# A change to a kernel

A Trainium2 kernel in raw Bass. Each change is traced through the code before it is run; then its result is given, and at the end why.

## The inputs

From the reference program:

~~~python
kernel_name = 'mk_metaformer_d1_conv_nhwc128_r4_08b6ea'
~~~

The reference program's inputs, by name, type and shape:

~~~text
x: float32 [1, 128, 128, 32]
L0_conv_Z_mask_row: float32 [1, 128, 128]
L0_conv_ln1_w: float32 [32]
L0_conv_ln1_b: float32 [32]
L0_conv_lrp_w: float32 [64, 32]
L0_conv_lrp_b: float32 [64]
L0_conv_gate_w: float32 [64, 32]
L0_conv_gate_b: float32 [64]
L0_conv_og_w: float32 [32, 32]
L0_conv_og_b: float32 [32]
L0_conv_ln2_w: float32 [32]
L0_conv_ln2_b: float32 [32]
L0_conv_op_w: float32 [32, 32]
L0_conv_out_bias: float32 [32]
L0_ffn_router_w: float32 [32, 8]
L0_ffn_router_b: float32 [8]
L0_ffn_expert_w: float32 [8, 32, 32]
L0_ffn_expert_b: float32 [8, 32]
~~~

## The kernel

This version passes the check below. Parts that the changes do not touch are left out, as marked.

~~~python
from contextlib import ExitStack
import concourse.bass as bass
from concourse import mybir
P = 128
N = 128
C = 32
E = 8
R = P // C
F1 = 4 * C
G = 8
JG = N // G
W = JG * C
# ... lines 13 to 24 stand in the diff
ACT = mybir.ActivationFunctionType
F32 = mybir.dt.float32
# ... lines 27 to 43 stand in the diff
        def sb(name, width, dt=F32):
            return ctx.enter_context(nc.sbuf_tensor(name, [P, width], dt))
        def sem(name):
            return ctx.enter_context(nc.semaphore(name))
        def grid(ap, inner=C):
            return ap.rearrange("p (j c) -> p j c", c=inner)
        ps = ctx.enter_context(nc.psum_tensor("ps", [P, 8, 512], F32))
        xk = sb("xk", N * C)
        xi = sb("xi", N * C)
# ... lines 53 to 78 stand in the diff
        tk = [sb(f"tk{n}", N * E) for n in range(3)]
        pair = sb("pair", 4 * N)
        w3 = sb("w3", N * C, BF16)
        w3F = sb("w3F", N * N // R, BF16)
        wcopy = sb("wcopy", 3 * W)
        rootT = [sb(f"rootT{h}", W) for h in range(2)]
        rootF = [sb(f"rootF{h}", W) for h in range(2)]
        stdF = [sb(f"stdF{h}", W) for h in range(2)]
        logitF = [sb(f"logitF{h}", W) for h in range(2)]
        root5 = sb("root5", N)
        warm_root = sb("warm_root", 1)
        def ecp(name):
            a, w = ecol[name]
            return early_sb[:, a:a + w]
# ... lines 93 to 120 stand in the diff
        s_lr = sem("lr_ready")
        s_tri = sem("tri_bank_ready")
        s_trs = sem("tri_stored")
        s_trd = sem("tri_stored_by_vector")
        s_clear = sem("padding_cleared")
# ... lines 126 to 133 left out
        s_t4 = sem("tri_transposed")
        s_f4 = sem("triF_ready")
# ... lines 136 to 182 left out
        def xrep(g, r, groups=1):
            at = r % 2 * HG * W + g % HG * W
# ... lines 185 to 188 left out
        def col(tile, g):
            return tile[:, g * W:(g + 1) * W]
        def square_home(g):
            return col(gates, g % 4)
        def x1_square_home(g):
            return col(ring, g) if g < HG else col(gates, g % HG)
        def by_chunk(tile, inner):
            return tile.rearrange("p (q g x) -> p g q x", q=CH, g=HG, x=C)[:, :, :, 0:inner]
# ... lines 197 to 207 left out
        def ring_bank(job):
            return ps[:, RING.index(job) % 4, :]
        def turn_bank(g):
            return ring_bank(("t", g)) if g < HG else ps[:, HELD + g % HG, :]
        def ring_wait(eng, job):
# ... lines 213 to 216 left out
            if kind == "t":
                if n in BY_VECTOR:
                    eng.wait_ge(s_f4v, BY_VECTOR.index(n) + 1)
                else:
                    eng.wait_ge(s_f4, copied_by_scalar(n))
# ... lines 222 to 224 left out
            eng.wait_ge(done, n + 1)
        def copied_by_scalar(g):
            return sum(n <= g and n not in BY_VECTOR for n in range(G))
        def triF_ready(eng, g):
            if g in BY_VECTOR:
                eng.wait_ge(s_f4v, BY_VECTOR.index(g) + 1)
            else:
                eng.wait_ge(s_f4, copied_by_scalar(g))
# ... lines 233 to 291 stand in the diff
                    to = xrep(2 * p, r, groups=2)
                    for e in range(R):
                        sp.dma_start(to[C * e:C * e + C, :],
                                     triF[C * r:C * r + C, 2 * p * W:(2 * p + 2) * W]).then_inc(s_xr[p][r], 16)
                if p % 2 == 0:
                    continue
                sp.wait_ge(s_sf, p // 2 + 1)
                for q in (p - 1, p):
                    for r in range(R):
                        sp.wait_ge(s_xr[q][r], 16 * R)
                        for g in (2 * q, 2 * q + 1):
                            row = g % HG * C + E * r
                            sp.dma_start(xrep(g, r)[0:P:C, :], stdF[p // 2][row:row + R, :]).then_inc(s_xd[q], 16)
            for g in range(G):
                sp.wait_ge(s_yf, g + 1)
                sp.dma_start(out[:, g * W:(g + 1) * W], col(xi, g)).then_inc(s_out, 16)
            sp.wait_ge(s_out, 16 * G)
        @block.gpsimd
        def _(pool):
# ... lines 311 to 343 stand in the diff
                pool.tensor_tensor(grid(square_home(g)), grid(col(tri, g)),
                                   nmean[:, g * JG:(g + 1) * JG].unsqueeze(2).broadcast_to([P, JG, C]),
# ... lines 346 to 351 stand in the diff
                pool.wait_ge(s_resp, g + 1)
                pool.tensor_tensor(col(xi, g), col(xi, g), col(xk, g), ALU.add).then_inc(s_x1, 1)
            pool.wait_ge(s_trs, 4)
# ... lines 355 to 361 stand in the diff
                centred4(g)
            residual(2)
            residual(3)
            closed(0)
# ... lines 366 to 370 left out
            def rank(n, at):
                v = grid(tk[at][:, n * HN * E:(n + 1) * HN * E], E)
                pool.wait_ge(s_cand[n], at // 2 + 1)
                pool.tensor_tensor(v, v, lcp("prio").unsqueeze(1).broadcast_to([P, HN, E]),
                                   ALU.mult).then_inc(s_rank[n], 1)
# ... lines 376 to 381 left out
            def product(g, *numbers):
                for n in numbers:
# ... lines 384 to 390 left out
                    pool.tensor_tensor(prod(g % 2, n), wcopy[:, a * W:(a + 1) * W], xrep(g, token_of(n)),
                                       ALU.mult).then_inc(s_pp, 1)
# ... lines 393 to 395 left out
            product(2, *POOL_N[0:2])
            rank(1, 2)
            product(2, POOL_N[2])
            second_weighed(1)
            product(3, *POOL_N)
            for g in range(4, G):
# ... lines 402 to 447 stand in the diff
                               ps[:, b, :].rearrange("p (c j) -> p j c", c=4), ACT.Copy).then_inc(s_trs, 1)
# ... lines 449 to 458 stand in the diff
            def out_gate(g):
                act.wait_ge(s_g, g + 1)
                act.activation(col(xk, g), ring_bank(("g", g)), ACT.Sigmoid, bias=lcp("og_b")).then_inc(s_gs, 1)
            def tri_std(h):
                act.wait_ge(s_tvar, HG * (h + 1))
                act.activation(std[:, h * HN:(h + 1) * HN], ssum[:, h * HN:(h + 1) * HN], ACT.Sqrt,
                               bias=eps[:, :], scale=1.0 / C).then_inc(s_tstd, 1)
            def root_copy(h):
                act.wait_ge(s_rt, h + 1)
                act.activation(rootF[h][:, :], ring_bank(("root", h)), ACT.Copy).then_inc(s_rf, 1)
# ... lines 469 to 477 left out
            def logit_copy(h):
                act.wait_ge(s_l, h + 1)
                act.activation(logitF[h][:, :], ring_bank(("logit", h)), ACT.Copy).then_inc(s_lf, 1)
            def logit_turn_copy(h):
                act.wait_ge(s_lt, h + 1)
                act.activation(by_group(logit[:, h * HN * E:(h + 1) * HN * E], C),
                               by_chunk(ring_bank(("turn", h)), C), ACT.Copy).then_inc(s_lg, 1)
            def probabilities(n):
                lo, hi = n * HN, (n + 1) * HN
                act.wait_ge(s_diff[n], 1)
                act.activation(pair[:, 2 * N + lo:2 * N + hi], pair[:, N + lo:N + hi], ACT.Sigmoid)\
                   .then_inc(s_prob[n], 1)
                act.activation(pair[:, 3 * N + lo:3 * N + hi], pair[:, N + lo:N + hi], ACT.Sigmoid,
# ... lines 491 to 497 stand in the diff
                act.wait_ge(s_wt, g + 1)
                act.activation(col(w3F, g), ring_bank(("w", g))[:, 0:W // 2].bitcast(BF16),
                               ACT.Copy).then_inc(s_wf, 1)
            def weights_copy(g, a):
                act.wait_ge(s_wb, 8 * g + (POOL_N[a] + 1))
                wait(act, s_pp, len(POOL_N) * g + (a + 1 - len(POOL_N)))
                act.activation(wcopy[:, a * W:(a + 1) * W], ps[:, HELD + POOL_N[a] % 4, :], ACT.Copy)\
# ... lines 505 to 574 left out
        @block.tensor
        def _(pe):
            def keep_warm(bank, count):
                for _ in range(count):
# ... lines 579 to 630 stand in the diff
                if g < HG:
                    ring_wait(pe, ("t", g))
                for q in range(CH):
                    t = pe.transpose(turn_bank(g)[:, q * P:(q + 1) * P],
                                     tri[:, g * W + q * P:g * W + (q + 1) * P], ident)
                t.then_inc(s_t4, 1)
            def out_gate(g):
                triF_ready(pe, g)
                ring_wait(pe, ("g", g))
                pe.matmul(ring_bank(("g", g)), lcp("w4")[:, 0:P], col(triF, g), start=True, stop=True).then_inc(s_g, 1)
            def turn_root(h):
                pe.wait_ge(s_rpad, h + 1)
                ring_wait(pe, ("root", h))
# ... lines 644 to 647 left out
            def slot_rows(g):
                return slice(C * g, C * g + C)
# ... lines 650 to 660 left out
            def update(g):
                pe.wait_ge(s_ts, g + 1)
                ring_wait(pe, ("u", g))
                pe.matmul(ring_bank(("u", g)), w4U[:, :], col(tri, g), start=True, stop=True).then_inc(s_u, 1)
            def centre_x1(g):
# ... lines 666 to 668 left out
                    pe.wait_ge(s_x1, sum(n <= g and n not in CLOSED_BY_VECTOR for n in range(G)))
                ring_wait(pe, ("z", g))
                pe.matmul(ring_bank(("z", g)), centre, col(xi, g), start=True, stop=True).then_inc(s_z, 1)
            def variance(h):
# ... lines 673 to 679 stand in the diff
                ring_wait(pe, ("std", h))
                for q in range(CH):
                    t = pe.transpose(ring_bank(("std", h))[:, q * P:(q + 1) * P], stdF[h][:, q * P:(q + 1) * P], ident)
                t.then_inc(s_st, 1)
            def logits(h):
                pe.wait_ge(s_zf, HG * (h + 1))
# ... lines 686 to 695 left out
            def turn_logits(h):
                pe.wait_ge(s_lf, h + 1)
                ring_wait(pe, ("turn", h))
                for q in range(CH):
                    t = pe.transpose(ring_bank(("turn", h))[:, q * P:(q + 1) * P], logitF[h][:, q * P:(q + 1) * P],
                                     ident)
                t.then_inc(s_lt, 1)
            def turn_weights(g):
                pe.wait_ge(s_part[g // HG], PARTS)
                ring_wait(pe, ("w", g))
                for q in range(CH):
                    n = g * CH + q
                    t = pe.transpose(ring_bank(("w", g))[:, q * P // 2:(q + 1) * P // 2].bitcast(BF16),
                                     w3[:, n * P:(n + 1) * P], ident_b[:, :])
                t.then_inc(s_wt, 1)
            pe.wait_ge(s_trs, 4)
            pe.wait_ge(s_trd, 4)
            turn_tri(0)
            turn_tri(1)
            out_gate(0)
            turn_tri(2)
            turn_tri(3)
            out_gate(1)
            for g in range(4, G):
# ... lines 720 to 722 left out
            ring_wait(pe, ("root", 0))
# ... lines 724 to 810 left out
        def _(dve):
            steps = [0]
            def link(ins):
                steps[0] += 1
                ins.then_inc(s_dve, 1)
                dve.wait_ge(s_dve, steps[0])
            last = [0, 0]
            def after(n):
                dve.wait_ge(s_dve, last[n])
            def mark(n, ins):
                steps[0] += 1
                ins.then_inc(s_dve, 1)
# ... lines 823 to 915 stand in the diff
            dve.tensor_copy(w4U[:, :], ps[:, 3, 0:P]).then_inc(s_w4, 1)
            dve.tensor_copy(selb[:, :], lcp("sel"))
            dve.tensor_copy(ident_b[:, :], ident).then_inc(s_w4, 1)
            for b in range(1, 8, 2):
                dve.wait_ge(s_tri, b + 1)
                dve.tensor_copy(grid(tri[:, :])[:, :, 4 * b:4 * b + 4],
                                ps[:, b, :].rearrange("p (c j) -> p j c", c=4)).then_inc(s_trd, 1)
            def half_of(stat, n):
                return stat[:, n * HN:(n + 1) * HN]
            def tri_sum(g):
                dve.tensor_reduce(ssum[:, g * JG:(g + 1) * JG], grid(col(tri, g)), AX_X, ALU.add).then_inc(s_tsum, 1)
            def tri_mean(p):
                dve.wait_ge(s_tsum, 2 * p + 2)
                at = slice(2 * p * JG, (2 * p + 2) * JG)
                dve.tensor_scalar(nmean[:, at], ssum[:, at], -1.0 / C, None, ALU.mult).then_inc(s_tmean, 1)
            def triF_copy(g):
                dve.wait_ge(s_t4, g + 1)
                dve.tensor_copy(col(triF, g), turn_bank(g)).then_inc(s_f4v, 1)
            def tri_squares(g):
                dve.wait_ge(s_tsq, g + 1)
# ... lines 936 to 942 stand in the diff
                dve.wait_ge(s_rb, g // HG + 1)
                triF_ready(dve, g)
                dve.tensor_tensor(col(tri, g), ps[:, HELD + g % HG, :], col(triF, g), ALU.mult).then_inc(s_ts, 1)
            def gated_update(g):
                dve.wait_ge(s_u, g + 1)
                dve.wait_ge(s_gs, g + 1)
                dve.scalar_tensor_tensor(out=col(xk, g), in0=ring_bank(("u", g)), scalar=cb[:, 0:1],
                                         in1=col(xk, g), op0=ALU.add, op1=ALU.mult).then_inc(s_ug, 1)
            def closed(g):
                dve.wait_ge(s_ug, g + 1)
                dve.wait_ge(s_resp, g + 1)
                dve.tensor_tensor(col(xi, g), col(xi, g), col(xk, g), ALU.add).then_inc(s_x1v, 1)
            def x1_root(h):
                dve.wait_ge(s_st, h + 1)
                dve.reciprocal(by_group(half_of(root5, h), R), by_chunk(ring_bank(("std", h)), C)[:, :, :, 0:C:E]).then_inc(s_r5, 1)
            dve.wait_ge(s_trs, 4)
            dve.wait_ge(s_trd, 4)
            tri_sum(0)
            tri_sum(1)
            tri_mean(0)
            triF_copy(1)
            tri_sum(2)
            tri_sum(3)
            tri_mean(1)
            triF_copy(3)
# ... lines 968 to 1001 left out
            first, rest, second = tk
# ... lines 1003 to 1059 left out
            def product(g, *numbers):
# ... lines 1061 to 1129 left out
_OUT = ((1, N, N, C), "float32")
def kernel(**inputs):
# ... lines 1132 to 1137 left out
    def blocks(m):
        out = _np.zeros((R, m.shape[0], R, m.shape[1]), f32)
        for r in range(R):
            out[r, :, r, :] = m
        return out.reshape(R * m.shape[0], R * m.shape[1])
    def rows(v, times=1):
        return _np.tile(v, times)[None, :].repeat(P, axis=0)
    def column(v):
        return _np.tile(v, R)[:, None]
    ident = _np.eye(P, dtype=f32)
    centre = blocks(_np.eye(C, dtype=f32) - _np.full((C, C), 1.0 / C, f32))
    sel = _np.zeros((R, C // E, E, 2, R, R, C), f32)
# ... lines 1150 to 1152 left out
    sel = sel.reshape(P, 2 * R * P)
    slot = _np.zeros((R, C, R, C), f32)
    slot_mean = _np.zeros((R, C, C), f32)
# ... lines 1156 to 1158 left out
    slot, slot_mean = slot.reshape(P, P), slot_mean.reshape(P, C)
    slot_bias = _np.zeros((R, C, R, R, E), f32)
    for g in range(R):
        for r in range(R):
            slot_bias[g, E * r, g, r, :] = a["router_b"]
    slot_bias = slot_bias.reshape(P, R * R * E)
    against_first = _np.eye(C, dtype=f32)
# ... lines 1166 to 1176 stand in the diff
        "expert": a["expert_w"].reshape(2, R * C, C).transpose(1, 0, 2).reshape(P, 2 * C),
        "expert_b": _np.concatenate([a["expert_b"].reshape(2, R, 1, C), _np.zeros((2, R, C - 1, C), f32)], axis=2)
# ... lines 1179 to 1194 stand in the diff
            for n, v in arrays.items()]
    out = nc.dram_tensor("out_0", (N, N * C), _mybir.dt.from_np(_np.dtype(_OUT[1])), kind="ExternalOutput").ap()
# ... lines 1197 to 1200 stand in the diff
~~~

## The check

Each version is built for the chip and then run in the instruction-level simulator with its race detector on. The run must end, and the outputs must be finite and agree with the reference within bounds. A version can fail by a data race, a semaphore race, a deadlock, NaN or inf, wrong values, a read of memory that it has not written, or a refusal by the build. The simulator fills memory that was never written with NaN and refuses most reads of bytes that still belong to an earlier tile. The race detector takes semaphore waits and drains, with what follows from them, as order. Queue order serves between TensorE's matmuls and transposes, except in the row-tile case below; on another engine it does not order a compute instruction's write after an earlier compute instruction's read, whatever the distance. It also counts as data races, when nothing orders them, two engines on one PSUM bank and 32-partition quadrant, reads included; two matmuls from different row tiles of one tiling mode into one bank and quadrant; and two Pool instructions in which different Q7 cores both read or both write the same 16 partitions, the cores being counted from each operand's start partition. A wait on an engine's compute instruction covers its earlier compute instructions. Most reads of SBUF or PSUM bytes last written under another tensor's name are refused, padding included.

## Change 1, to the kernel above

~~~diff
--- before.py
+++ after.py
@@ -13,12 +13,8 @@
 CH = JG // R
 PARTS = 3
 HG = G // 2
-WARM = 11
+WARM = 9
 STAY_WARM = 12
-PIECES = [(0, 1), (1, 1), (2, 1), (3, 1), (4, 2), (6, 2)]
-ROOTED = 4
-GUESS = 0x5F3759DF - (1 << 22) - (1 << 31)
-ITERATIONS = 3
 LN_C_EPS = 1e-6
 LN_EPS = 1e-5
 ALU = mybir.AluOpType
@@ -27,17 +23,21 @@
 BF16 = mybir.dt.bfloat16
 I32 = mybir.dt.int32
 AX_X = mybir.AxisListType.X
-EARLY = [("w1", R * F1), ("b1", F1), ("ln1_w", 1), ("ln1_b", 1), ("centre", P), ("mean", P), ("ident", P)]
+HEAD = [("centre", P), ("z_scale", 1), ("z_bias", 1)]
+NORM = [("ident", P), ("slot_mean", C), ("slot_first", P)]
+EARLY = [("w1", R * F1), ("b1", R * F1), ("ln1_w", 1), ("ln1_b", 1), ("against_first", P), ("first", P)]
 LATE = [("mask", N), ("w4", R * 2 * C), ("router", R * E), ("expert", 2 * C), ("expert_b", 2 * C),
-        ("ln2_w", 1), ("ln2_b", 1), ("og_b", 1), ("out_b", 1), ("sel", 2 * R * P), ("slot", P), ("slot_mean", C),
-        ("slot_bias", HG * C), ("against_first", P), ("prio", E)]
+        ("ln2_w", 1), ("ln2_b", 1), ("og_b", 1), ("out_b", 1), ("sel", 2 * R * P), ("slot", P),
+        ("slot_bias", HG * C), ("prio", E)]
 def columns(parts):
     at, out = 0, {}
     for name, width in parts:
         out[name] = (at, width)
         at += width
     return out, at
-def bass_metaformer(nc, x_k, x_F, early, late, out):
+def bass_metaformer(nc, x_F, head, norm, early, late, out):
+    hcol, HW = columns(HEAD)
+    ncol, NW = columns(NORM)
     ecol, EW = columns(EARLY)
     lcol, LW = columns(LATE)
     with ExitStack() as ctx:
@@ -53,26 +53,27 @@
         lr = sb("lr", 2 * C * N)
         tri = sb("tri", N * C)
         triF = sb("triF", N * C)
+        head_sb = sb("head_sb", HW)
+        norm_sb = sb("norm_sb", NW)
         early_sb = sb("early_sb", EW)
         late_sb = sb("late_sb", LW)
         work = sb("work", 8 * W)
         ring = work[:, 0:4 * W]
         gates = work[:, 4 * W:8 * W]
-        ering = ring[:, 0:2 * W]
-        fring = ring[:, 2 * W:4 * W]
         prod1 = sb("prod1", 8 * W)
-        stats = sb("stats", 4 * N)
-        nmean, ssum, std, rstd = (stats[:, n * N:(n + 1) * N] for n in range(4))
+        stats = sb("stats", 3 * N)
+        nmean, ssum, std = (stats[:, n * N:(n + 1) * N] for n in range(3))
         ones_b = sb("ones_b", P, BF16)
         warm = sb("warm", W, BF16)
-        lnb = sb("lnb", P)
-        w1in = sb("w1in", R * F1)
+        lnb = lr[:, R * F1:R * F1 + P]
+        w1in = lr[:, 0:R * F1]
         wexp = sb("wexp", 2 * C)
         w1 = sb("w1m", R * F1)
         w4U = sb("w4U", P)
         w4in = sb("w4in", P)
         cb = sb("cb", 1)
         eps = sb("eps", 1)
+        eps1 = sb("eps1", 1)
         selb = sb("selb", 2 * R * P, BF16)
         ident_b = sb("ident_b", P, BF16)
         logit = sb("logit", N * E)
@@ -93,28 +94,37 @@
         def lcp(name):
             a, w = lcol[name]
             return late_sb[:, a:a + w]
-        ident = ecp("ident")
+        def hcp(name):
+            a, w = hcol[name]
+            return head_sb[:, a:a + w]
+        def ncp(name):
+            a, w = ncol[name]
+            return norm_sb[:, a:a + w]
+        ident = ncp("ident")
         mask = lcp("mask")
-        centre = ecp("centre")
+        centre = hcp("centre")
+        s_head = sem("head_loaded")
+        s_norm = sem("norm_constants_loaded")
         s_early = sem("early_loaded")
         s_late = sem("late_loaded")
-        s_xk = [sem(f"xk_loaded{n}") for n in range(len(PIECES))]
-        s_xi = sem("xi_loaded")
+        s_x = [sem(f"x_loaded{g}") for g in range(G)]
         s_ones = sem("ones_ready")
         s_p2 = sem("second_norm_parameters_ready")
         s_dve = sem("dve_step")
-        s_mean = sem("sums_ready")
-        s_sum = sem("sum_ready")
-        s_cent = [sem(f"centred{n}") for n in range(len(PIECES))]
-        s_sq = sem("squares_ready")
-        s_var = sem("variance_ready")
-        s_std = sem("std_ready")
+        s_az = sem("x_centred")
+        s_asq = sem("x_squares_ready")
+        s_azc = sem("x_centred_copied")
+        s_av = sem("x_variance_ready")
+        s_as = sem("x_std_ready")
+        s_ast = sem("x_std_transposed")
+        s_arp = sem("x_root_ready")
+        s_art = sem("x_root_transposed")
+        s_arf = sem("x_root_F_ready")
+        s_arb = sem("x_root_spread")
+        s_xn = sem("x_normalised")
         s_lnb = sem("shift_ready")
         s_brow = sem("bias_row_ready")
         s_w1 = sem("w1_ready")
-        s_xs = sem("scaled_ready")
-        s_tp = sem("transposed")
-        s_xT = sem("xT_ready")
         s_proj = sem("projected")
         s_gate = sem("gate_ready")
         s_gm = sem("masked_gate_ready")
@@ -233,59 +243,28 @@
         def wait(eng, semaphore, value):
             if not isinstance(value, int) or value > 0:
                 eng.wait_ge(semaphore, value)
-        def groups(eng, body):
-            body(0, 0)
-            body(1, 1)
-            with eng.Fori(1, G // 2) as turn:
-                body(turn * 2, 0)
-                body(turn * 2 + 1, 1)
-        def ahead(eng, first, then):
-            first(0, 0)
-            first(1, 1)
-            then(0, 0)
-            first(2, 0)
-            then(1, 1)
-            with eng.Fori(1, G // 2 - 1) as turn:
-                first(turn * 2 + 1, 1)
-                then(turn * 2, 0)
-                first(turn * 2 + 2, 0)
-                then(turn * 2 + 1, 1)
-            first(G - 1, 1)
-            then(G - 2, 0)
-            then(G - 1, 1)
-        def between(eng, start, before, first, after):
-            start()
-            with eng.Fori(1, G // 2 - 1) as turn:
-                for n in range(2):
-                    before(turn * 2 + n, n)
-                    first(turn * 2 + (n + 1), 1 - n)
-                    after(turn * 2 + n, n)
-            before(G - 2, 0)
-            first(G - 1, 1)
-            after(G - 2, 0)
-            before(G - 1, 1)
-            after(G - 1, 1)
         HN = N // 2
-        def piece(tile, n, inner=1):
-            g, count = PIECES[n]
-            return tile[:, g * JG * inner:(g + count) * JG * inner]
-        def squares(n):
-            return piece(triF, n, C)
-        def per_token(tile, n):
-            return piece(tile, n).unsqueeze(2).broadcast_to([P, PIECES[n][1] * JG, C])
-        def half(slot, p):
-            b = 4 * slot + 2 * p
-            return ps[:, b:b + 2, :].rearrange("p b (r f) -> p f (b r)", f=F1)
-        def gates_half(slot, p):
-            return grid(gates[:, (2 * slot + p) * W:(2 * slot + p + 1) * W], 8)
+        def unit_bank(u):
+            return 2 * (u % 4)
+        def unit_out(u):
+            b = unit_bank(u)
+            return ps[:, b:b + 2, :].rearrange("p q (r f) -> p f (q r)", f=F1)
+        def unit_gates(u):
+            return grid(gates[:, u % 4 * W:(u % 4 + 1) * W], 8)
+        def first_tokens(u):
+            return slice(8 * u, 8 * u + 8)
+        VAR_BANK, STD_BANK, ROOT_BANK, W1_BANK = 4, 5, 6, 7
+        def spread_bank(g):
+            return g
         @block.sync
         def _(sp):
-            for n in range(len(PIECES)):
-                sp.dma_start(piece(xk, n, C), piece(x_k, n, C)).then_inc(s_xk[n], 16)
-                if n == 0:
-                    sp.dma_start(early_sb[:, :], early).then_inc(s_early, 16)
+            sp.dma_start(head_sb[:, :], head).then_inc(s_head, 16)
+            for g in range(G):
+                sp.dma_start(col(xi, g), col(x_F, g)).then_inc(s_x[g], 16)
+                if g == 2:
+                    sp.dma_start(norm_sb[:, :], norm).then_inc(s_norm, 16)
+            sp.dma_start(early_sb[:, :], early).then_inc(s_early, 16)
             sp.dma_start(late_sb[:, :], late).then_inc(s_late, 16)
-            sp.dma_start(xi[:, :], x_F).then_inc(s_xi, 16)
             for p in range(G // 2):
                 sp.wait_ge(s_zf, 2 * p + 2)
                 for r in range(R):
@@ -311,33 +290,22 @@
             pool.memset(ones_b[:, :], 1.0).then_inc(s_ones, 1)
             pool.memset(warm[:, :], 1.0).then_inc(s_ones, 1)
             pool.memset(eps[:, :], LN_EPS).then_inc(s_ones, 1)
-            pool.memset(rootT[0][:, :], 0.0).then_inc(s_clear, 1)
-            pool.memset(rootT[1][:, :], 0.0).then_inc(s_clear, 1)
-            def centred(n):
-                pool.wait_ge(s_mean, n)
-                v = grid(piece(xk, n, C))
-                pool.tensor_tensor(v, v, per_token(nmean, n), ALU.add).then_inc(s_cent[n], 1)
-            def masked(g, slot, p):
-                pool.wait_ge(s_gate, 2 * g + (p + 1))
-                v = gates_half(slot, p)
-                m = mask[:, bass.ds(g * JG + 8 * p, 8)].unsqueeze(1).broadcast_to([P, 2 * C, 8])
-                pool.tensor_tensor(v, v, m, ALU.mult).then_inc(s_gm, 1)
-            centred(1)
-            centred(2)
-            centred(3)
+            pool.memset(eps1[:, :], LN_C_EPS * LN_EPS).then_inc(s_ones, 1)
+            for h in range(2):
+                pool.memset(rootT[h][:, :], 0.0).then_inc(s_clear, 1)
+            for h in range(2):
+                pool.wait_ge(s_clear, h + 1)
+                pool.memset(grid(rootT[h][:, :])[:, :, R:R + 1], 1.0).then_inc(s_clear, 1)
+            pool.memset(w3[:, :], 0.0).then_inc(s_clear, 1)
             pool.wait_ge(s_late, 16)
-            masked(0, 0, 0)
-            centred(4)
-            masked(0, 0, 1)
-            masked(1, 1, 0)
-            centred(5)
-            masked(1, 1, 1)
             pool.tensor_scalar(w4in[:, :], lcp("w4")[:, P:2 * P], lcp("ln2_w"), None, ALU.mult).then_inc(s_p2, 1)
-            pool.memset(w3[:, :], 0.0).then_inc(s_clear, 1)
-            with pool.Fori(1, G // 2) as turn:
-                for n in range(2):
-                    for p in range(2):
-                        masked(turn * 2 + n, n, p)
+            def masked(u):
+                pool.wait_ge(s_gate, u + 1)
+                pool.tensor_tensor(unit_gates(u), unit_gates(u),
+                                   mask[:, first_tokens(u)].unsqueeze(1).broadcast_to([P, 2 * C, 8]),
+                                   ALU.mult).then_inc(s_gm, 1)
+            for u in range(2 * G):
+                masked(u)
             def centred4(g):
                 pool.wait_ge(s_tmean, g // 2 + 1)
                 wait(pool, s_tvar, g - 3)
@@ -346,6 +314,7 @@
                                    ALU.add).then_inc(s_cen, 1)
             def residual(g):
                 triF_ready(pool, g)
+                pool.wait_ge(s_x[g], 16)
                 pool.tensor_tensor(col(xi, g), col(xi, g), col(triF, g), ALU.add).then_inc(s_resp, 1)
             def closed(g):
                 pool.wait_ge(s_ug, g + 1)
@@ -355,7 +324,6 @@
             pool.wait_ge(s_trd, 4)
             for g in range(4):
                 centred4(g)
-            pool.wait_ge(s_xi, 16)
             residual(0)
             residual(1)
             for g in range(4, G):
@@ -402,46 +370,39 @@
                 product(g, *POOL_N)
         @block.scalar
         def _(act):
-            def square_piece(n):
-                act.wait_ge(s_cent[n], 1)
-                act.activation(squares(n), piece(xk, n, C), ACT.Square).then_inc(s_sq, 1)
-            def root_piece(n):
-                act.wait_ge(s_var, n + 1)
-                act.activation(piece(std, n), piece(ssum, n), ACT.Sqrt).then_inc(s_std, 1)
-            def evacuate(g, slot):
-                act.wait_ge(s_tp, g + 1)
-                act.activation(fring[:, slot * W:(slot + 1) * W], ps[:, 4 * slot, :], ACT.Copy, bias=1.0)\
-                   .then_inc(s_xT, 1)
-            act.wait_ge(s_ones, 1)
-            act.activation(pair[:, 0:1], ones_b[:, 0:1], ACT.Sqrt)
-            square_piece(0)
+            def load_roots():
+                act.activation(warm_root[:, :], eps[:, :], ACT.Sqrt)
+            def load_gates():
+                act.activation(warm_root[:, :], eps[:, :], ACT.Sigmoid)
+            def x_square(g):
+                act.wait_ge(s_az, g + 1)
+                act.activation(col(triF, g), ps[:, g % 4, :], ACT.Square).then_inc(s_asq, 1)
+            def x_std(h):
+                act.wait_ge(s_av, h + 1)
+                act.activation(stdF[h][:, :], ps[:, VAR_BANK, :], ACT.Sqrt, bias=eps1[:, :],
+                               scale=1.0 + LN_EPS).then_inc(s_as, 1)
+            def x_root_copy(h):
+                act.wait_ge(s_art, h + 1)
+                act.activation(rootF[h][:, :], ps[:, ROOT_BANK, :], ACT.Copy).then_inc(s_arf, 1)
+            def gate(u):
+                act.wait_ge(s_proj, u + 1)
+                act.activation(unit_gates(u), unit_out(u)[:, 0:2 * C, :], ACT.Sigmoid).then_inc(s_gate, 1)
+            act.wait_ge(s_ones, 4)
+            load_roots()
+            for g in range(6):
+                x_square(g)
+            x_std(0)
+            x_square(6)
+            x_square(7)
             act.wait_ge(s_early, 16)
             act.activation(w1in[:, :], ecp("w1"), ACT.Identity, scale=ecp("ln1_w")).then_inc(s_lnb, 1)
-            act.activation(lnb[:, :], ecp("mean"), ACT.Identity, scale=ecp("ln1_b")).then_inc(s_lnb, 1)
-            root_piece(0)
-            square_piece(1)
-            evacuate(0, 0)
-            square_piece(2)
-            root_piece(1)
-            square_piece(3)
-            root_piece(2)
-            def gate(p):
-                def body(g, slot):
-                    act.wait_ge(s_proj, 2 * g + (p + 1))
-                    act.activation(gates_half(slot, p), half(slot, p)[:, 0:2 * C, :],
-                                   ACT.Sigmoid).then_inc(s_gate, 1)
-                return body
-            def start():
-                evacuate(1, 1)
-                root_piece(3)
-                gate(0)(0, 0)
-                gate(1)(0, 0)
-                gate(0)(1, 1)
-                evacuate(2, 0)
-                square_piece(4)
-                gate(1)(1, 1)
-                square_piece(5)
-            between(act, start, gate(0), evacuate, gate(1))
+            act.activation(lnb[:, :], ecp("first"), ACT.Identity, scale=ecp("ln1_b")).then_inc(s_lnb, 1)
+            x_root_copy(0)
+            x_std(1)
+            load_gates()
+            x_root_copy(1)
+            for u in range(2 * G):
+                gate(u)
             for b in range(0, 8, 2):
                 act.wait_ge(s_tri, b + 1)
                 act.activation(grid(tri[:, :])[:, :, 4 * b:4 * b + 4],
@@ -449,10 +410,6 @@
             def triF_copy(g):
                 act.wait_ge(s_t4, g + 1)
                 act.activation(col(triF, g), turn_bank(g), ACT.Copy).then_inc(s_f4, 1)
-            def load_roots():
-                act.activation(warm_root[:, :], eps[:, :], ACT.Sqrt)
-            def load_gates():
-                act.activation(warm_root[:, :], eps[:, :], ACT.Sigmoid)
             def square4(g):
                 act.wait_ge(s_cen, g + 1)
                 act.activation(square_home(g), square_home(g), ACT.Square).then_inc(s_tsq, 1)
@@ -491,7 +448,7 @@
                                scale=-1.0).then_inc(s_prob[n], 1)
             def round_part(n, part):
                 act.wait_ge(s_rem[n], part + 1)
-                act.wait_ge(s_clear, 3)
+                act.wait_ge(s_clear, 5)
                 act.activation(w3part(n, part), grid(tk[0][:, n * HN * E:(n + 1) * HN * E], E),
                                ACT.Copy).then_inc(s_part[n], 1)
             def w3_copy(g):
@@ -579,52 +536,91 @@
                     pe.matmul(ps[:, bank, :], ones_b[:, :], warm[:, :], start=True, stop=True)
             pe.wait_ge(s_ones, 2)
             keep_warm(6, WARM)
-            pe.wait_ge(s_lnb, 2)
-            pe.matmul(ps[:, 7, :], lnb[:, :], ecp("w1"), start=True, stop=False)
-            pe.matmul(ps[:, 7, :], centre, w1in[:, :], start=False, stop=True).then_inc(s_brow, 1)
-            def turn_x(g, slot):
-                pe.wait_ge(s_xs, g + 1)
-                wait(pe, s_lr, 2 * g - 3)
+            def centre_x(g):
+                if g == 0:
+                    pe.wait_ge(s_head, 16)
+                pe.wait_ge(s_x[g], 16)
+                if g >= 4:
+                    pe.wait_ge(s_azc, g - 3)
+                pe.matmul(ps[:, g % 4, :], centre, col(xi, g), start=True, stop=True).then_inc(s_az, 1)
+            def x_variance(h):
+                if h == 0:
+                    pe.wait_ge(s_norm, 16)
+                else:
+                    pe.wait_ge(s_as, 1)
+                pe.wait_ge(s_asq, HG * (h + 1))
+                for g in range(HG):
+                    m = pe.matmul(ps[C * g:C * g + C, VAR_BANK, :], ncp("slot_mean"), col(triF, HG * h + g),
+                                  start=True, stop=True)
+                m.then_inc(s_av, 1)
+            def x_turn_std(h):
+                pe.wait_ge(s_as, h + 1)
+                wait(pe, s_arp, h)
                 for q in range(CH):
-                    t = pe.transpose(ps[:, 4 * slot, q * P:(q + 1) * P],
-                                     ering[:, slot * W + q * P:slot * W + (q + 1) * P], ident)
-                t.then_inc(s_tp, 1)
-            def project(p):
-                def body(g, slot):
-                    if p == 0:
-                        pe.wait_ge(s_xT, g + 1)
-                    else:
-                        wait(pe, s_lr, 2 * g - 2)
-                    for q in range(2 * p, 2 * p + 2):
-                        for b in range(2):
-                            rows = slice(P // 2 * b, P // 2 * (b + 1))
-                            m = pe.matmul(ps[:, 4 * slot + 2 * p + b, q % 2 * 2 * F1:(q % 2 + 1) * 2 * F1],
-                                          fring[rows, slot * W + q * P:slot * W + (q + 1) * P],
-                                          w1[rows, 2 * F1 * b:2 * F1 * (b + 1)], start=True, stop=True)
-                    m.then_inc(s_proj, 1)
-                return body
-            def start():
-                turn_x(0, 0)
-                pe.wait_ge(s_w1, 1)
-                project(0)(0, 0)
-                turn_x(1, 1)
-                project(1)(0, 0)
-                project(0)(1, 1)
-                project(1)(1, 1)
-                turn_x(2, 0)
-            between(pe, start, project(0), turn_x, project(1))
+                    t = pe.transpose(ps[:, STD_BANK, q * P:(q + 1) * P], stdF[h][:, q * P:(q + 1) * P], ident)
+                t.then_inc(s_ast, 1)
+            def x_turn_root(h):
+                pe.wait_ge(s_arp, h + 1)
+                wait(pe, s_arf, h)
+                for q in range(CH):
+                    t = pe.transpose(ps[:, ROOT_BANK, q * P:(q + 1) * P], rootT[h][:, q * P:(q + 1) * P], ident)
+                t.then_inc(s_art, 1)
+            def x_spread(h):
+                pe.wait_ge(s_arf, h + 1)
+                if h == 0:
+                    pe.wait_ge(s_azc, G)
+                else:
+                    pe.wait_ge(s_w1, 1)
+                for g in range(HG):
+                    rows = slice(C * g, C * g + C)
+                    m = pe.matmul(ps[:, spread_bank(HG * h + g), :], ncp("slot_first")[rows, :], rootF[h][rows, :],
+                                  start=True, stop=True)
+                m.then_inc(s_arb, 1)
+            def first_weights():
+                pe.wait_ge(s_lnb, 2)
+                pe.matmul(ps[:, W1_BANK, :], ecp("against_first"), w1in[:, :], start=True, stop=False)
+                pe.matmul(ps[:, W1_BANK, :], lnb[:, :], ecp("w1"), start=False, stop=True).then_inc(s_brow, 1)
+            def project(u):
+                if u < 4:
+                    pe.wait_ge(s_xn, 2 * u + 2)
+                else:
+                    pe.wait_ge(s_lr, u - 3)
+                g, p = u // 2, u % 2
+                for q, b in ((0, 0), (1, 1), (1, 0), (0, 1)):
+                    rows = slice(P // 2 * b, P // 2 * (b + 1))
+                    at = g * W + (2 * p + q) * P
+                    m = pe.matmul(ps[:, unit_bank(u) + q, 2 * F1 * b:2 * F1 * (b + 1)], xk[rows, at:at + P],
+                                  w1[rows, 2 * F1 * b:2 * F1 * (b + 1)], start=True, stop=True)
+                m.then_inc(s_proj, 1)
+            for g in range(6):
+                centre_x(g)
+            x_variance(0)
+            centre_x(6)
+            centre_x(7)
+            x_turn_std(0)
+            first_weights()
+            x_turn_root(0)
+            x_variance(1)
+            x_spread(0)
+            x_turn_std(1)
+            pe.wait_ge(s_w1, 1)
+            x_turn_root(1)
+            project(0)
+            x_spread(1)
+            for u in range(1, 2 * G):
+                project(u)
             pe.wait_ge(s_p2, 1)
             pe.wait_ge(s_lr, 2 * G - 2)
             for to, left, right in ((ps[:, 3, 0:P], centre, w4in[:, :]),
                                     (ps[:, 3, P:P + 1], lcp("w4")[:, P:2 * P], lcp("ln2_b")),
-                                    (ps[:, 2, 0:2 * C], lcp("against_first"), lcp("expert"))):
+                                    (ps[:, 2, 0:2 * C], ecp("against_first"), lcp("expert"))):
                 pe.matmul(to, left, right, start=True, stop=True).then_inc(s_brow, 1)
             pe.wait_ge(s_lr, 2 * G)
             for c in range(C):
                 if c == 8:
                     pe.wait_ge(s_w4, 1)
-                m = pe.matmul(ps[:, c // 4, (c % 4) * N:(c % 4 + 1) * N], lr[:, c * N:(c + 1) * N],
-                              lr[:, (C + c) * N:(C + c + 1) * N], start=True, stop=True)
+                m = pe.matmul(ps[:, c // 4, (c % 4) * N:(c % 4 + 1) * N], lr[:, (C + c) * N:(C + c + 1) * N],
+                              lr[:, c * N:(c + 1) * N], start=True, stop=True)
                 if c % 4 == 3:
                     m.then_inc(s_tri, 1)
             def turn_tri(g):
@@ -673,7 +669,7 @@
                 pe.wait_ge(s_q5, HG * (h + 1))
                 ring_wait(pe, ("var", h))
                 for g in range(HG):
-                    m = pe.matmul(ring_bank(("var", h))[slot_rows(g), :], lcp("slot_mean"), x1_square_home(HG * h + g),
+                    m = pe.matmul(ring_bank(("var", h))[slot_rows(g), :], ncp("slot_mean"), x1_square_home(HG * h + g),
                                   start=True, stop=True)
                 m.then_inc(s_v5, 1)
             def turn_std(h):
@@ -823,93 +819,36 @@
                 last[n] = steps[0]
             def over(small, n, inner):
                 return small.unsqueeze(2).broadcast_to([P, n, inner])
-            def sum_piece(n):
-                dve.wait_ge(s_xk[n], 16)
-                link(dve.tensor_reduce(piece(ssum, n), grid(piece(xk, n, C)), AX_X, ALU.add))
-                if n == 0:
-                    v = grid(piece(xk, 0, C))
-                    dve.scalar_tensor_tensor(out=v, in0=per_token(ssum, 0), scalar=-1.0 / C, in1=v,
-                                             op0=ALU.mult, op1=ALU.add).then_inc(s_cent[0], 1)
-                else:
-                    dve.tensor_scalar(piece(nmean, n), piece(ssum, n), -1.0 / C, None, ALU.mult).then_inc(s_mean, 1)
-            def sum_squares(n):
-                dve.wait_ge(s_sq, n + 1)
-                dve.tensor_reduce(piece(ssum, n), grid(squares(n)), AX_X, ALU.add).then_inc(s_sum, 1)
-                dve.wait_ge(s_sum, n + 1)
-                part = 1.0 if n < ROOTED else 0.5
-                m = dve.tensor_scalar(piece(ssum, n), piece(ssum, n), part * (1.0 + LN_EPS) / C,
-                                      part * LN_C_EPS * LN_EPS, ALU.mult, ALU.add)
-                if n < ROOTED:
-                    m.then_inc(s_var, 1)
-                else:
-                    link(m)
-                    guess(piece(rstd, n), piece(ssum, n))
-            def normalise_piece(n):
-                dve.wait_ge(s_std, n + 1)
-                link(dve.reciprocal(piece(rstd, n), piece(std, n)))
-            def guess(root, halved):
-                link(dve.tensor_scalar(root.bitcast(I32), halved.bitcast(I32), -0.5, float(GUESS), ALU.mult, ALU.add))
-            def refine(root, halved, temp):
-                link(dve.tensor_tensor(temp, root, root, ALU.mult))
-                link(dve.tensor_tensor(temp, temp, halved, ALU.mult))
-                link(dve.scalar_tensor_tensor(out=root, in0=temp, scalar=-1.5, in1=root, op0=ALU.add, op1=ALU.mult))
-            def refine_piece(n):
-                refine(piece(rstd, n), piece(ssum, n), piece(std, n))
-            def scaled(g, slot):
-                wait(dve, s_tp, g - 1)
-                dve.tensor_tensor(grid(ering[:, slot * W:(slot + 1) * W]), grid(xk[:, :])[:, bass.ds(g * JG, JG), :],
-                                  over(rstd[:, bass.ds(g * JG, JG)], JG, C), ALU.mult).then_inc(s_xs, 1)
-            def gated_part(g, slot, p):
-                dve.wait_ge(s_gm, 2 * g + (p + 1))
-                dve.tensor_tensor(grid(lr[:, :], N)[:, :, bass.ds(g * JG + 8 * p, 8)],
-                                  half(slot, p)[:, 2 * C:4 * C, :], gates_half(slot, p),
-                                  ALU.mult).then_inc(s_lr, 1)
-            def gated(g, slot):
-                gated_part(g, slot, 0)
-                gated_part(g, slot, 1)
-            def start():
-                sum_piece(0)
-                sum_squares(0)
-                sum_piece(1)
-                normalise_piece(0)
-                scaled(0, 0)
-                sum_piece(2)
-                dve.wait_ge(s_brow, 1)
-                dve.scalar_tensor_tensor(out=w1[:, :].rearrange("p (r f) -> p r f", f=F1),
-                                         in0=ecp("b1").unsqueeze(1).broadcast_to([P, R, F1]), scalar=1.0 / (P // 2),
-                                         in1=ps[:, 7, :].rearrange("p (r f) -> p r f", f=F1),
-                                         op0=ALU.mult, op1=ALU.add).then_inc(s_w1, 1)
-                sum_squares(1)
-                sum_piece(3)
-                normalise_piece(1)
-                scaled(1, 1)
-                sum_squares(2)
-                sum_squares(3)
-                sum_piece(4)
-                normalise_piece(2)
-                scaled(2, 0)
-                sum_piece(5)
-                normalise_piece(3)
-                gated_part(0, 0, 0)
-                scaled(3, 1)
-                gated_part(0, 0, 1)
-                sum_squares(4)
-                gated_part(1, 1, 0)
-                for _ in range(ITERATIONS):
-                    refine_piece(4)
-                scaled(4, 0)
-                gated_part(1, 1, 1)
-                sum_squares(5)
-                gated(2, 0)
-                scaled(5, 1)
-                for _ in range(ITERATIONS):
-                    refine_piece(5)
-                gated(3, 1)
-            start()
-            for g in range(4, G):
-                if g + 2 < G:
-                    scaled(g + 2, g % 2)
-                gated(g, g % 2)
+            def z_copied(g):
+                if g == 0:
+                    dve.wait_ge(s_head, 16)
+                dve.wait_ge(s_asq, g + 1)
+                dve.tensor_scalar(col(xk, g), ps[:, g % 4, :], hcp("z_scale"), hcp("z_bias"), ALU.mult,
+                                  ALU.add).then_inc(s_azc, 1)
+            def x_root(h):
+                dve.wait_ge(s_clear, 4)
+                dve.wait_ge(s_ast, h + 1)
+                dve.reciprocal(by_chunk(rootT[h][:, :], R),
+                               by_chunk(ps[:, STD_BANK, :], C)[:, :, :, 0:C:E]).then_inc(s_arp, 1)
+            def normalised(g):
+                dve.wait_ge(s_arb, g // HG + 1)
+                dve.wait_ge(s_azc, g + 1)
+                dve.tensor_tensor(col(xk, g), ps[:, spread_bank(g), :], col(xk, g), ALU.mult).then_inc(s_xn, 1)
+            def gated(u):
+                dve.wait_ge(s_gm, u + 1)
+                dve.tensor_tensor(grid(lr[:, :], N)[:, :, first_tokens(u)], unit_out(u)[:, 2 * C:4 * C, :],
+                                  unit_gates(u), ALU.mult).then_inc(s_lr, 1)
+            for g in range(G):
+                z_copied(g)
+            x_root(0)
+            dve.wait_ge(s_brow, 1)
+            dve.tensor_tensor(w1[:, :], ps[:, W1_BANK, :], ecp("b1"), ALU.add).then_inc(s_w1, 1)
+            normalised(0)
+            x_root(1)
+            for g in range(1, G):
+                normalised(g)
+            for u in range(2 * G):
+                gated(u)
             dve.wait_ge(s_brow, 4)
             dve.tensor_tensor(wexp[:, :], ps[:, 2, 0:2 * C], lcp("expert_b"), ALU.add)
             dve.tensor_tensor(cb[:, :], ps[:, 3, P:P + 1], lcp("out_b"), ALU.add)
@@ -936,7 +875,7 @@
                 dve.tensor_reduce(ssum[:, g * JG:(g + 1) * JG], grid(square_home(g)), AX_X, ALU.add)\
                    .then_inc(s_tvar, 1)
             def tri_root(h):
-                dve.wait_ge(s_clear, 2)
+                dve.wait_ge(s_clear, 4)
                 dve.wait_ge(s_tstd, h + 1)
                 dve.reciprocal(by_chunk(rootT[h][:, :], R), by_group(half_of(std, h), R)).then_inc(s_rpad, 1)
             def tri_scaled(g):
@@ -1166,11 +1105,20 @@
     against_first[0, :] = -1.0
     against_first[:, 0] = 0.0
     prio = rows(_np.arange(E, 0, -1).astype(f32))
+    first = _np.zeros((C, C), f32)
+    first[:, 0] = 1.0
+    head_row = (_np.arange(P) % C == 0).astype(f32)[:, None]
+    slot_first = slot.copy().reshape(R, C, R, C)
+    slot_first[:, :, :, 0] = 0.0
+    slot_first[:, R, :, 0] = 1.0
+    w1 = _np.concatenate([a["gate_w"].T, a["lrp_w"].T], axis=1)
+    b1 = _np.zeros((C, F1), f32)
+    b1[0] = _np.concatenate([a["gate_b"], a["lrp_b"]])
     fields = {
-        "w1": blocks(_np.concatenate([a["gate_w"].T, a["lrp_w"].T], axis=1)),
-        "b1": rows(_np.concatenate([a["gate_b"], a["lrp_b"]])),
-        "ln1_w": column(a["ln1_w"]), "ln1_b": column(a["ln1_b"]), "ident": ident,
-        "centre": centre, "mean": blocks(_np.full((C, C), 1.0 / C, f32)),
+        "centre": centre, "z_scale": 1.0 - head_row, "z_bias": head_row,
+        "ident": ident, "slot_mean": slot_mean, "slot_first": slot_first.reshape(P, P),
+        "w1": blocks(w1), "b1": blocks(b1), "ln1_w": column(a["ln1_w"]), "ln1_b": column(a["ln1_b"]),
+        "against_first": blocks(against_first), "first": blocks(first),
         "mask": a["Z_mask_row"][0].T,
         "w4": _np.concatenate([blocks(a["og_w"].T), blocks(a["op_w"].T)], axis=1),
         "router": blocks(a["router_w"]),
@@ -1179,16 +1127,13 @@
         .transpose(1, 2, 0, 3).reshape(P, 2 * C),
         "ln2_w": column(a["ln2_w"]), "ln2_b": column(a["ln2_b"]),
         "og_b": column(a["og_b"]), "out_b": column(a["out_bias"]),
-        "against_first": blocks(against_first), "slot_bias": slot_bias,
-        "sel": sel, "slot": slot, "slot_mean": slot_mean, "prio": prio,
+        "slot_bias": slot_bias, "sel": sel, "slot": slot, "prio": prio,
     }
-    x = a["x"][0]
-    by_half = _np.arange(N).reshape(-1, 2, 2, 2).transpose(0, 2, 1, 3).reshape(N)
+    def packed(parts):
+        return _np.ascontiguousarray(_np.concatenate([fields[n] for n, _ in parts], axis=1))
     arrays = {
-        "in_x_k": _np.ascontiguousarray(x.transpose(1, 0, 2)[:, by_half]).reshape(N, N * C),
-        "in_x_F": _np.ascontiguousarray(x.reshape(N, N // R, R, C).transpose(2, 3, 1, 0)).reshape(P, N * N // R),
-        "in_early": _np.ascontiguousarray(_np.concatenate([fields[n] for n, _ in EARLY], axis=1)),
-        "in_late": _np.ascontiguousarray(_np.concatenate([fields[n] for n, _ in LATE], axis=1)),
+        "in_x_F": _np.ascontiguousarray(a["x"][0].reshape(N // R, R, N, C).transpose(1, 3, 0, 2)).reshape(P, N * N // R),
+        "in_head": packed(HEAD), "in_norm": packed(NORM), "in_early": packed(EARLY), "in_late": packed(LATE),
     }
     nc = _bacc.Bacc("TRN2", target_bir_lowering=False, num_devices=1)
     args = [nc.dram_tensor(n, v.shape, _mybir.dt.from_np(v.dtype), kind="ExternalInput").ap()
@@ -1197,4 +1142,4 @@
     bass_metaformer(nc, *args, out)
     r = _run(nc, [arrays], core_ids=[0])
     by_channel = r.results[0]["out_0"].reshape(R, C, N // R, N)
-    return by_channel.transpose(3, 2, 0, 1).reshape(_OUT[0])
+    return by_channel.transpose(2, 0, 3, 1).reshape(_OUT[0])
~~~

### Trace

1. Hunks in order.
- Constants: `WARM` 9; new `HEAD`, `NORM` fields; `b1` widens to `R * F1`; `x_k` goes.
- Buffers: `head_sb`, `norm_sb`, `eps1` added; `lnb`, `w1in` become views of `lr`; `stats` shrinks; `ering`, `fring` go.
- Semaphores: `s_head`, `s_norm`, `s_x[g]`, `s_az` to `s_xn` replace the old first-phase set.
- Helpers: `unit_bank(u) = 2 * (u % 4)`; `VAR_BANK` 4, `STD_BANK` 5, `ROOT_BANK` 6, `W1_BANK` 7; `spread_bank(g) = g`.
- Sync: `xi` loaded per group.
- Pool: five `s_clear` memsets, `masked(u)`, `s_x[g]` wait in `residual`.
- Scalar: `x_square`, `x_std`, `x_root_copy`, `gate`; `s_clear` wait 5.
- TensorE: `centre_x` to `project`; triangle operands swapped; `slot_mean` from `norm_sb`.
- Vector: `z_copied`, `x_root`, `normalised`, `gated`; `s_clear` wait 4.
- Host: new fields, `x_F` and output layouts.

2. Sizes: JG 16, W 512, CH 4, HG 4, F1 128, R 4. A `[128, 512]` fp32 output fills one bank.

3. Banks 0 to 3, `centre_x`. Do two engines meet? g=0 writes bank 0 and raises `s_az` to 1; `x_square(0)` waits for 1, raises `s_asq`; `z_copied(0)` waits `s_asq >= 1`, so Scalar and Vector read in turn. g=4 waits `s_azc >= 1`, g=7 waits `s_azc >= 4`, which is `z_copied(3)` on bank 3. The waits match the banks.

4. Bank 4. `x_variance(0)` waits `s_asq >= 4`, writes four 32-partition column slices with full 128-row operands, so there are no row tiles. `x_variance(1)` waits `s_as >= 1` (the read by `x_std(0)`) and `s_asq >= 8`. `x_spread(1)` rewrites bank 4 after `x_turn_std(1)` waited `s_as >= 2`. Closed by those waits.

5. Banks 5, 6, 7. `x_turn_std(1)` waits `s_arp >= 1`; `x_turn_root(1)` waits `s_arp >= 2` and `s_arf >= 1`. `x_spread(1)` writes banks 4 to 7 after `s_arf >= 2` (bank 6 read), `s_w1 >= 1` (bank 7 read) and the earlier `s_arp >= 2` (bank 5 read). Each of its four row tiles has its own bank through `spread_bank(HG * h + g)`. `x_spread(0)` waits `s_azc >= G` before banks 0 to 3. All four readers are covered.

6. `project` against `normalised`. u=0 waits `s_xn >= 2` and writes banks 0, 1, read by `normalised(0)`, `(1)`; u=3 waits `s_xn >= 8` for banks 6, 7; u=4 waits `s_lr >= 1`, `gated(0)`, which follows `masked(0)` and `gate(0)`. u=15 waits `s_lr >= 12`, `gated(11)`, banks 6, 7. Can it deadlock? `project(0)` needs `normalised(1)`, behind `x_root(1)`, which needs `s_ast >= 2` from `x_turn_std(1)`, earlier on TensorE. `x_root_copy(1)` needs `x_turn_root(1)`, also earlier. No cycle forms.

7. Row tiles inside `project`. The old code wrote `ps[:, 4 * slot + 2 * p + b, ...]`: the bank followed `b`, the row half, so each row tile owned a bank. The new line is `pe.matmul(ps[:, unit_bank(u) + q, 2 * F1 * b:2 * F1 * (b + 1)], xk[rows, at:at + P], w1[rows, ...])` with `rows = slice(P // 2 * b, P // 2 * (b + 1))`. The bank now follows `q`. For u=0:
- (0,0): rows 0 to 63, bank 0, columns 0 to 255.
- (1,1): rows 64 to 127, bank 1, columns 256 to 511.
- (1,0): rows 0 to 63, bank 1, columns 0 to 255.
- (0,1): rows 64 to 127, bank 0, columns 256 to 511.
The stationary operand has 64 partitions and 128 columns, so each output spans all four quadrants.

8. Is anything between the second and third matmul? The loop holds no wait and no drain; the only increment is `m.then_inc(s_proj, 1)` on the last. The Trainium skill, page "TensorE: Matmul & The Clock Gate", states that the row tile position follows the operands' start partition and that matmuls in distinct row groups run concurrently, a few ns apart. The Trainium skill, page "PSUM — Partial Sum Buffer", states that two TensorE writes from different row tiles of one tiling mode into one bank and quadrant collide, and that software must synchronise them. Matmuls (1,1) and (1,0) are adjacent, both 64-row, start at partitions 64 and 0, and write bank 1; disjoint columns do not separate them. The check grants queue order between TensorE instructions except across row tiles. (0,0) and (0,1) form the same pair on bank 0. This is a bank race in every `project(u)`, first at u=0, on every schedule.

9. `lnb`, `w1in` inside `lr`. Scalar writes columns 0 to 639 after `s_early`; `first_weights` reads after `s_lnb >= 2`. `gated(0)` overwrites `lr` on Vector after `dve.wait_ge(s_brow, 1)`, the completion of the last reader. The name stays `lr`, so no foreign-name read arises.

10. `s_clear` counts: two zero memsets (1, 2), two column memsets (3, 4), `w3` (5). Is the wait `h + 1` ambiguous? h=0 waits 1; h=1 waits 2, and Pool completes in queue order, so the second increment is the `rootT[1]` memset. Consumers wait 4 and 5, which agree with the count. `s_ones` reaches 4 with `eps1`; Scalar waits 4.

11. `rootT` reuse. `x_root(h)` writes inner 0 to 3, column R holds 1.0, the rest 0. `tri_root` later rewrites inner 0 to 3, after `s_xn` work that followed `x_turn_root`. The 1.0 column stays for the second phase; whether `slot` ignores row R is set in lines 1156 to 1158, left out.

12. `gates` and `xk`. `gate(4)` rewrites slot 0 after `s_proj >= 5`, which follows `s_lr >= 1`. `normalised(g)` updates `xk` in place after `s_azc >= g + 1`, one PSUM input only. `col(triF, g)` squares are read by `x_variance` long before `triF_copy`. These hold.

13. `warm_root`. `load_roots` and `load_gates` both write it on Scalar; between them `x_variance` waits chain `s_asq` to `s_av`, and `x_std(0)` waits on `s_av`, which covers the first write.

14. `load_gates` against later `load_roots` calls, and the swapped triangle operands with the new host transposes, rest partly on lines left out; any fault there comes after `project(0)`.

15. Removed blocks took `s_xi`, `s_xk`, `s_tp`, `s_xT`, `s_xs`; `residual` gains `s_x[g]`. The `s_late` wait stays on Pool and reaches TensorE through `s_p2`. `ident` reaches Vector's `ident_b` copy through `s_norm`, `s_av` and `s_ast`. SBUF grows by about 3 KiB.

16. Weighing: steps 3 to 6 and 9 to 15 close or concern later, merely possible faults. Step 8 is certain and is met at `project(0)`, before any output. The forecast is a data race: row tiles 64 and 0 writing PSUM bank 1 with no order between them.

Verdict before the run: it fails with a data race (chance of passing: 6 in 100).

### Result

The version failed with a data race.

~~~text
PsumBankConflict: PSUM bank conflict (core 0): PE WRITE(ps) and the earlier PE WRITE(ps) both use PSUM bank 1, partitions 0-31, and nothing orders them: the earlier instruction is PE instruction #49 and engine PE is only synchronized with PE instructions through #43. PSUM collision: two Tensor Engine matmuls from different row tiles (stationary operands at SBUF partitions 64 and 0, tiling mode 64x128) write the same PSUM bank quadrant (partitions 0-127 and 0-127) without ordering. The PE array runs different row tiles of one tiling mode concurrently; on trn2 this is NRT error 1004 (PSUM_COLLISION) at 4 or more fp32 columns per matmul and silently wrong sums at 1-2 columns.
Prior Instruction I-748 :  PE Matmult out=[dt.float32@ps_set+768:[[4096, 128], [1, 256]]] in=[dt.float32@w1m_set+33024:[[512, 64], [1, 256]], dt.float32@xk_set+262272:[[4096, 64], [1, 128]]] start_tensor_calc=True stop_tensor_calc=True tile_size=(64, 128) tile_position=(64, 0) 
Current Instruction I-749 :  PE Matmult out=[dt.float32@ps_set+512:[[4096, 128], [1, 256]]] in=[dt.float32@w1m_set:[[512, 64], [1, 256]], dt.float32@xk_set+128:[[4096, 64], [1, 128]]] start_tensor_calc=True stop_tensor_calc=True tile_size=(64, 128) tile_position=(0, 0) 
~~~

## Trying a fix

Steps 7 and 8 found it. I-748 is matmul (1,1) at tile_position (64, 0), ps column 768; I-749 is (1,0) at (0, 0), column 512, both in bank 1. The repair takes all 128 rows per bank, since `w1` is block-diagonal, so no row tile remains.

~~~diff
--- before.py
+++ after.py
@@ -587,9 +587,7 @@
                     pe.wait_ge(s_lr, u - 3)
                 g, p = u // 2, u % 2
-                for q, b in ((0, 0), (1, 1), (1, 0), (0, 1)):
-                    rows = slice(P // 2 * b, P // 2 * (b + 1))
+                for q in range(2):
                     at = g * W + (2 * p + q) * P
-                    m = pe.matmul(ps[:, unit_bank(u) + q, 2 * F1 * b:2 * F1 * (b + 1)], xk[rows, at:at + P],
-                                  w1[rows, 2 * F1 * b:2 * F1 * (b + 1)], start=True, stop=True)
+                    m = pe.matmul(ps[:, unit_bank(u) + q, :], xk[:, at:at + P], w1[:, :], start=True, stop=True)
                 m.then_inc(s_proj, 1)
             for g in range(6):
~~~

Each bank of a unit now has one matmul of 128 rows and 512 columns, which fills it exactly. The columns keep their places, so `unit_out` and the token order stand. Both terms of `w1` come from `blocks`, hence the added products are zeros. `s_proj` still rises once per unit, and no buffer or wait is added. The remaining risk is a later fault that the first one hid, likely in left-out lines; a pass is expected. Chance of passing: 85 in 100.

The patched version passed the check.

The run confirms that full-row matmuls in `project` close the conflict on both banks; the patched version was not run on a chip. It cures the fault with no added wait, and gives up the overlap of the two row tiles by multiplying the zero blocks of `w1`. The cause's "no row tile remains" holds for `project` alone: `x_spread` keeps 32-row tiles, each with its own bank.

## Why change 1 failed

The Trainium skill, page "PSUM — Partial Sum Buffer", gives the rule: matmuls from different row tiles of one tiling mode may not write one bank and quadrant unordered, disjoint columns included. Before the change, `ps[:, 4 * slot + 2 * p + b, ...]` gave each row tile a bank. A chip would be harmed too: at 256 fp32 columns per matmul, message and page give error 1004.

The trace in hindsight. Steps 7 and 8 decided it and hold. Step 15 is false in "SBUF grows by about 3 KiB": the printed changes add 675 fp32 columns (`head_sb` 130, `norm_sb` 288, `early_sb` 256, `eps1` 1) and remove 928 (`lnb` 128, `w1in` 512, `stats` 128, `late_sb` 160), so use shrinks by 253 columns, about 1 KiB. Steps 11 and 14 rested on left-out lines; the patched version passed with those parts unchanged. The pair (0,0) and (0,1) on bank 0 was not reported; the patched version removes it as well.

To carry over. When a change reorders or re-indexes matmuls whose operands are partition slices such as `xk[rows, ...]`, list the start partition, the PSUM bank and the output quadrants of each one. Two row tiles of one tiling mode need separate banks, separate 32-partition quadrants of one bank, or a wait or an explicit drain between them; separate columns of one bank and quadrant do not suffice.
